# A change to a kernel

A Trainium2 kernel in raw Bass for eight cores. Each change is traced through the code before it is run; then its result is given, and at the end why.

## The inputs

From the reference program:

~~~python
kernel_name = 'mk_seq_postln_d1_jaxref_1024_720e92'
def setup_inputs(seed: int = 0):
    np.random.seed(seed)
    _w = jnp.asarray
    def _L0_attn_setup():
        import jax, jax.numpy as jnp
        import numpy as np
        EPS_LAM = 1e-08
        LN_EPS = 1e-05
        def _linear_recurrence(lam, values):
            B, T, D = values.shape
            a = jnp.broadcast_to(lam[None, None, :], (B, T, D))
            def combine(e1, e2):
                a1, b1 = e1
                a2, b2 = e2
                return (a1 * a2, a2 * b1 + b2)
            _, h = jax.lax.associative_scan(combine, (a, values), axis=1)
            return h
        key = jax.random.key(seed)
        ks = jax.random.split(key, 8)
        B, T, D = (8, 8192, 1024)
        x = jax.random.normal(ks[0], (B, T, D), dtype=jnp.float32)
        log_lambda_raw = jax.random.normal(ks[1], (D,), dtype=jnp.float32) * 0.5 - 1.0
        Wb = jax.random.normal(ks[2], (D, D), dtype=jnp.float32) / np.sqrt(D)
        bb = jnp.zeros((D,), dtype=jnp.float32)
        Wc = jax.random.normal(ks[3], (D, D), dtype=jnp.float32) / np.sqrt(D)
        bc = jnp.zeros((D,), dtype=jnp.float32)
        gamma = jnp.ones((D,), dtype=jnp.float32)
        beta = jnp.zeros((D,), dtype=jnp.float32)
        return {'x': x, 'log_lambda_raw': log_lambda_raw, 'Wb': Wb, 'bb': bb, 'Wc': Wc, 'bc': bc, 'gamma': gamma, 'beta': beta}
    _L0_attn_in = _L0_attn_setup()
    def _L0_ffn_setup():
        import jax, jax.numpy as jnp
        import numpy as np
        INT8_MAX = 127.0
        def _absmax_scale(x, axes):
            amax = jnp.max(jnp.abs(x), axis=axes, keepdims=True)
            return jnp.maximum(amax, 1e-12) / INT8_MAX
        key = jax.random.key(seed)
        k1, k2 = jax.random.split(key)
        lhs = jax.random.normal(k1, (4, 8192, 1024), dtype=jnp.float32)
        rhs = jax.random.normal(k2, (1024, 1024), dtype=jnp.float32)
        return {'lhs': lhs, 'rhs': rhs}
    _L0_ffn_in = _L0_ffn_setup()
    _d = {
        "L0_attn_x": _L0_attn_in["x"],
        "L0_attn_log_lambda_raw": _L0_attn_in["log_lambda_raw"],
        "L0_attn_Wb": _L0_attn_in["Wb"],
        "L0_attn_bb": _L0_attn_in["bb"],
        "L0_attn_Wc": _L0_attn_in["Wc"],
        "L0_attn_bc": _L0_attn_in["bc"],
        "L0_attn_gamma": _L0_attn_in["gamma"],
        "L0_attn_beta": _L0_attn_in["beta"],
        "L0_ffn_rhs": _L0_ffn_in["rhs"],
    }
    _x0 = _d["L0_attn_x"]
    _d["L0_attn_x"] = jax.random.normal(jax.random.fold_in(jax.random.key(seed), 1), (8, 8192, 1024), dtype=_x0.dtype)
    del _x0
    return _d
~~~

## The kernel

This version passes the check below.

~~~python
import contextlib
import numpy as np
import concourse.bass as bass
import concourse.mybir as mybir
from concourse.bass_utils import run_bass_kernel_spmd
F32 = mybir.dt.float32
BF16 = mybir.dt.bfloat16
AF = mybir.ActivationFunctionType
OP = mybir.AluOpType
AX = mybir.AxisListType
C23 = 12582912.0
C52 = 6755399441055744.0
LN_EPS = 1e-5
D = 1024
NDT = D // 128
CT = 256
def build_nc(T=8192):
    NT = T // 128
    NCH = T // CT
    NH = 2 * NCH
    nc = bass.Bass("TRN2", target_bir_lowering=False)
    xd = nc.dram_tensor("x", [T, D], F32, kind="ExternalInput")
    xTd = nc.dram_tensor("xT", [NH, 128, 4 * CT], F32, kind="ExternalInput")
    wbTd = nc.dram_tensor("wbT", [4, 128, NDT * 256], F32, kind="ExternalInput")
    wcTd = nc.dram_tensor("wcT", [D, D], F32, kind="ExternalInput")
    rhsTd = nc.dram_tensor("rhsT", [D, D], F32, kind="ExternalInput")
    lrd = nc.dram_tensor("lraw", [128, NDT], F32, kind="ExternalInput")
    bbd = nc.dram_tensor("bb", [128, NDT], F32, kind="ExternalInput")
    bcd = nc.dram_tensor("bc", [D], F32, kind="ExternalInput")
    gad = nc.dram_tensor("gamma", [D], F32, kind="ExternalInput")
    bed = nc.dram_tensor("beta", [D], F32, kind="ExternalInput")
    yd = nc.dram_tensor("y", [T, D], F32, kind="ExternalOutput")
    with contextlib.ExitStack() as stk:
        E = stk.enter_context
        def sbt(name, shape, dt=F32):
            return E(nc.sbuf_tensor(name, shape, dt))
        def sems(names):
            return [E(nc.semaphore(n)) for n in names.split()]
        wbh = sbt("wbh", [128, NDT * D], BF16)
        wbl = sbt("wbl", [128, NDT * D], BF16)
        wsh = sbt("wsh", [128, 7 * 4 * 512], BF16)
        wsl = sbt("wsl", [128, 7 * 4 * 512], BF16)
        qrs = sbt("qrs", [128, NDT * D], BF16)
        gam = sbt("gam", [128, D])
        bet = sbt("bet", [128, D])
        bcr = sbt("bcr", [128, D])
        csr = sbt("csr", [128, D])
        XT = [sbt(f"XT{i}", [128, 4 * CT]) for i in range(2)]
        xh = sbt("xh", [128, NDT * CT], BF16)
        xl = sbt("xl", [128, NDT * CT], BF16)
        gS = sbt("gS", [128, NDT * CT])
        car = sbt("car", [128, NDT])
        Sb = [sbt(f"Sb{i}", [128, 512]) for i in range(2)]
        ah = sbt("ah", [128, 7 * 512], BF16)
        al = sbt("al", [128, 7 * 512], BF16)
        pool = sbt("pool", [128, 8 * D])
        qb = [sbt(f"qb{i}", [128, D], BF16) for i in range(2)]
        qT = [sbt(f"qT{i}", [128, D], BF16) for i in range(2)]
        junk = sbt("junk", [128, D], BF16)
        idf = sbt("idf", [128, 128])
        small = sbt("small", [128, 64])
        stats = [sbt(f"stats{p}", [128, 32]) for p in range(4)]
        def pl(i, n=1):
            return pool[:, i * D:(i + n) * D]
        X = [pl(0), pl(1)]
        Z = [pl(2), pl(3), pl(4), pl(5)]
        Tb, Aq = pl(6), pl(7)
        def xrow(i):
            return X[i % 2] if i < NT - 2 else XT[i % 2][:]
        def zt(i):
            return Z[i % 4] if i < NT - 2 else (xh, xl)[i % 2][:].bitcast(F32)
        ST = [pl(2 * n, 2) for n in range(4)]
        RS = [csr[:], Z[2], Z[3], Tb, Aq, csr[:], Z[2], Z[3]]
        WT = [qrs[:].bitcast(F32)[:, i * 2048:(i + 1) * 2048] for i in range(2)]
        G = gS[:].rearrange("p (k t) -> p k t", k=NDT)
        def gq(tile, half):
            return G[:, half * 4:half * 4 + 4, tile * 128:tile * 128 + 128]
        def blocks(t):
            return t.rearrange("p (k t) -> p k t", k=4)
        def piece(w, r):
            return blocks(w[:, r * 512:(r + 1) * 512])
        PSRC = [gq(0, 0), blocks(Sb[0][:]), gq(0, 1), blocks(Sb[1][:]), gq(0, 1), gq(1, 0), gq(1, 1)]
        WP = [2, 4, 0, 5, 1, 3, 6]
        def wcomb(w, m, k):
            return w[:, (m * 4 + k) * 512:(m * 4 + k + 1) * 512]
        def wcombs(w, m0, m1, k):
            return w[:].rearrange("p (m k f) -> p m k f", m=7, k=4)[:, m0:m1, k, :]
        def col(o, w=1):
            return small[:, o:o + w]
        lamc, omc, bbc, nbb, csc, ics = (col(8 * j, 8) for j in range(6))
        wS, wN, cxc, i127, eps, ncx = (col(48 + j) for j in range(6))
        u12 = col(56, 4)
        SCI = {nm: j for j, nm in enumerate(
            ("szn0", "szn1", "mu1", "be1", "sq1", "va1", "rs1", "sr1", "mu2", "be2", "sq2", "va2", "rs2",
             "nm2", "am", "sro", "ivs", "sr2", "mu3", "be3", "sq3", "va3", "rs3", "nm3"))}
        def sc(i, nm):
            o = SCI[nm]
            return stats[i % 4][:, o:o + 1]
        ps1 = [E(nc.psum_tensor(f"psa{i}", [128, 512], F32)) for i in range(3)]
        ps2 = [E(nc.psum_tensor(f"psb{i}", [128, 512], F32)) for i in range(3)]
        ps3 = [E(nc.psum_tensor(f"psc{i}", [128, 512], F32)) for i in range(2)]
        ld_lam, ld_bb, ld_g, ld_be, ld_bc = sems("ld_lam ld_bb ld_g ld_be ld_bc")
        ld_wb = sems("ld_wb0 ld_wb1 ld_wb2 ld_wb3 ld_wb4")
        ld_wc = sems("ld_wc0 ld_wc1 ld_wc2 ld_wc3")
        ld_r = sems("ld_r0 ld_r1 ld_r2 ld_r3 ld_r4 ld_r5 ld_r6 ld_r7")
        ld_xT = sems("ld_xT0 ld_xT1")
        ld_x = sems("ld_x0 ld_x1")
        st_y = sems("st_y0 st_y1 st_y2 st_y3")
        g_iota, v_id, v_set, a_lam, v_om, a_wh, v_wl = sems("g_iota v_id v_set a_lam v_om a_wh v_wl")
        a_sc, v_T, a_cr, a_cs, v_cr, v_cs2 = sems("a_sc v_T a_cr a_cs v_cr v_cs2")
        a_bb, p_bc, v_bc = sems("a_bb p_bc v_bc")
        v_mx, v_cs, a_rA, a_rq, p_cs, a_csr = sems("v_mx v_cs a_rA a_rq p_cs a_csr")
        ld_rT = sems("ld_rT0 ld_rT1")
        a_xh, g_xl, p_m1, v_scan, v_car, v_S, a_ph, g_pl = sems("a_xh g_xl p_m1 v_scan v_car v_S a_ph g_pl")
        g_xc, g_xb, p_m2, v_z, v_s1, v_t, a_s1, v_r1 = sems("g_xc g_xb p_m2 v_z v_s1 v_t a_s1 v_r1")
        v_s2, a_s2, a_nm2, a_n2, v_am, a_A, v_q = sems("v_s2 a_s2 a_nm2 a_n2 v_am a_A v_q")
        ld_qT = sems("ld_qT0 ld_qT1")
        p_m3, v_t3, v_r2, v_s3, a_s3, a_nm3, a_y = sems("p_m3 v_t3 v_r2 v_s3 a_s3 a_nm3 a_y")
        def quarter(w, n, k0=0, k1=NDT):
            return w[:].rearrange("p (k f) -> p k f", k=NDT)[:, k0:k1, n * 256:(n + 1) * 256]
        def stq(n, k0=0, k1=NDT):
            return ST[n].rearrange("p (k f) -> p k f", k=NDT)[:, k0:k1, :]
        with nc.Block() as blk:
            @blk.sync
            def _(e):
                def load_xT(m):
                    if m >= 2:
                        e.wait_ge(a_xh, m - 1)
                        e.wait_ge(g_xl, m - 1)
                    e.dma_start(XT[m % 2][:], xTd.ap()[m]).then_inc(ld_xT[m % 2], 16)
                def load_x(i):
                    if i >= NT - 2:
                        e.wait_ge(a_xh, i + 1)
                        e.wait_ge(g_xl, i + 1)
                        e.wait_ge(g_xc, i - 1)
                    elif i >= 2:
                        e.wait_ge(v_r1, i - 1)
                    else:
                        wc_gone(0)
                    e.dma_start(xrow(i), bass.AP(xd, i * 128 * D, [[D, 128], [1, D]])).then_inc(ld_x[i % 2], 16)
                def load_wc(n):
                    e.wait_ge(v_wl, n + 1)
                    e.dma_start(ST[n].rearrange("p (k f) -> p k f", k=2),
                                bass.AP(wcTd, n * 128 * D, [[D, 128], [512 * D, 2], [1, D]])).then_inc(ld_wc[n], 16)
                def wc_gone(n):
                    e.wait_ge(a_cr, 2 * n + 2)
                    e.wait_ge(v_T, 4 * n + 4)
                    e.wait_ge(v_cr, 2 * n + 2)
                def load_r(j):
                    if 1 <= j < 5:
                        wc_gone(2 + (j - 1) // 2)
                    elif j >= 5:
                        e.wait_ge(a_rq, j - 4)
                    e.dma_start(RS[j], bass.AP(rhsTd, j * 128 * D, [[D, 128], [1, D]])).then_inc(ld_r[j], 16)
                def turn_r(j):
                    if j == 0:
                        e.wait_ge(a_cs, 4)
                        e.wait_ge(v_cs2, 4)
                    e.wait_ge(a_rq, j + 1)
                    e.dma_start_transpose(qrs[:].rearrange("p (k f) -> p k f", k=NDT)[:, :, j * 128:(j + 1) * 128],
                                          qT[j % 2][:]).then_inc(ld_rT[j % 2], 16)
                def turn_q(i):
                    if i >= 2:
                        e.wait_ge(p_m3, 2 * (i - 2) + 2)
                    else:
                        e.wait_ge(ld_rT[i], 64)
                    e.wait_ge(v_q, i + 1)
                    e.dma_start_transpose(qT[i % 2][:].rearrange("p (k f) -> p k f", k=NDT),
                                          qb[i % 2][:]).then_inc(ld_qT[i % 2], 16)
                def store_y(i):
                    e.wait_ge(a_y, i + 1)
                    e.dma_start(bass.AP(yd, i * 128 * D, [[D, 128], [1, D]]), zt(i)).then_inc(st_y[i % 4], 16)
                load_xT(0)
                e.dma_start(ST[0][:, 0:1024], wbTd.ap()[0, :, 0:1024]).then_inc(ld_wb[0], 16)
                e.dma_start(ST[0][:, 1024:2048], wbTd.ap()[0, :, 1024:2048]).then_inc(ld_wb[4], 16)
                load_xT(1)
                for n in range(1, 4):
                    e.dma_start(ST[n], wbTd.ap()[n]).then_inc(ld_wb[n], 16)
                load_xT(2)
                load_xT(3)
                for n in range(4):
                    load_wc(n)
                load_r(0)
                load_xT(4)
                load_xT(5)
                e.dma_start(bcr[:], bass.AP(bcd, 0, [[0, 128], [1, D]])).then_inc(ld_bc, 16)
                load_x(0)
                e.dma_start(bet[:], bass.AP(bed, 0, [[0, 128], [1, D]])).then_inc(ld_be, 16)
                load_x(1)
                load_r(1)
                load_r(2)
                load_r(3)
                load_r(4)
                e.dma_start(gam[:], bass.AP(gad, 0, [[0, 128], [1, D]])).then_inc(ld_g, 16)
                for j in range(3):
                    turn_r(j)
                    load_r(5 + j)
                turn_r(3)
                turn_r(4)
                for c in range(NCH - 1):
                    load_x(2 * c + 2)
                    if c == NCH - 2:
                        load_x(NT - 1)
                    if c == 0:
                        turn_r(5)
                    if c + 3 < NCH:
                        load_xT(2 * c + 6)
                    if c == 0:
                        turn_r(6)
                    if c + 3 < NCH:
                        load_xT(2 * c + 7)
                    if c == 0:
                        turn_r(7)
                    if c:
                        store_y(2 * c - 2)
                    turn_q(2 * c)
                    if c:
                        store_y(2 * c - 1)
                    if c < NCH - 2:
                        load_x(2 * c + 3)
                    turn_q(2 * c + 1)
                turn_q(NT - 2)
                store_y(NT - 4)
                turn_q(NT - 1)
                for i in range(NT - 3, NT):
                    store_y(i)
                for r in range(4):
                    e.wait_ge(st_y[r], 16 * (NT // 4))
            @blk.gpsimd
            def _(e):
                e.iota(idf[:], [[1, 128]], channel_multiplier=0,
                       allow_small_or_imprecise_dtypes=True).then_inc(g_iota, 1)
                e.iota(junk[:, 0:128], [[0, 128]], channel_multiplier=1,
                       allow_small_or_imprecise_dtypes=True).then_inc(g_iota, 1)
                def x_lo(m):
                    c, h = m // 2, m % 2
                    e.wait_ge(a_xh, m + 1)
                    if c >= 2:
                        e.wait_ge(p_m1, 4 * c)
                    hi, lo = (ah, al) if c == 0 else (xh, xl)
                    e.tensor_tensor(lo[:, h * 1024:(h + 1) * 1024], XT[m % 2][:],
                                    hi[:, h * 1024:(h + 1) * 1024], OP.subtract).then_inc(g_xl, 1)
                def g_lo(c, r):
                    e.wait_ge(a_ph, 7 * c + r + 1)
                    e.tensor_tensor(piece(al, r), PSRC[r], piece(ah, r), OP.subtract).then_inc(g_pl, 1)
                def x_bc(i):
                    e.wait_ge(ld_x[i % 2], 16 * (i // 2 + 1))
                    if i < 2:
                        e.wait_ge(a_cr, 4)
                        e.wait_ge(v_T, 8)
                        e.wait_ge(v_cr, 4)
                        e.wait_ge(v_bc, 2)
                    elif i < 4:
                        e.wait_ge(a_rq, i + 5)
                    if i >= NT - 2:
                        e.wait_ge(p_m1, 4 * NCH)
                    elif i >= 4:
                        e.wait_ge(st_y[i % 4], 16 * (i // 4))
                    e.tensor_tensor(zt(i), xrow(i), bcr[:], OP.add).then_inc(g_xc, 1)
                def x_beta(i):
                    e.wait_ge(g_xc, i + 1)
                    if i == 0:
                        e.wait_ge(ld_be, 16)
                    e.tensor_tensor(xrow(i), xrow(i), bet[:], OP.add).then_inc(g_xb, 1)
                for m in range(4):
                    x_lo(m)
                for r in range(7):
                    g_lo(0, r)
                x_bc(0)
                x_bc(1)
                x_beta(0)
                x_beta(1)
                for c in range(NCH - 1):
                    for r in range(3):
                        g_lo(c + 1, r)
                    if c + 2 < NCH:
                        x_lo(2 * c + 4)
                    g_lo(c + 1, 3)
                    g_lo(c + 1, 4)
                    if c + 2 < NCH:
                        x_lo(2 * c + 5)
                    g_lo(c + 1, 5)
                    g_lo(c + 1, 6)
                    for i in (2 * c + 2, 2 * c + 3):
                        x_bc(i)
                        x_beta(i)
            @blk.tensor
            def _(e):
                def mm1(c, g):
                    n = 4 * c + g
                    b = n % 3
                    hi, lo = (ah, al) if c == 0 else (xh, xl)
                    if g == 0:
                        e.wait_ge(a_xh, 2 * c + 1)
                    if n >= 3:
                        e.wait_ge(v_scan, 2 * (n - 3) + 2)
                    idx = 0
                    for t, (wt, xt) in enumerate(((wbh, hi), (wbl, hi), (wbh, lo))):
                        if t == 1 and c == 0:
                            e.wait_ge(v_wl, g + 1)
                        if t == 2 and g == 0:
                            e.wait_ge(g_xl, 2 * c + 2)
                        for kk in range(NDT):
                            if t == 0 and kk % 4 == 0 and c == 0:
                                e.wait_ge(a_wh, 1 + kk // 4 if g == 0 else g + 2)
                            if t == 0 and kk == 4 and g == 0:
                                e.wait_ge(a_xh, 2 * c + 2)
                            for jo in range(2):
                                j = 2 * g + jo
                                ins = e.matmul(ps1[b][:, jo * CT:(jo + 1) * CT],
                                               wt[:, kk * D + j * 128: kk * D + (j + 1) * 128],
                                               xt[:, kk * CT:(kk + 1) * CT],
                                               start=(idx == 0), stop=(idx == 47))
                                idx += 1
                    ins.then_inc(p_m1, 1)
                def bias_row(h):
                    idx = 0
                    for u, m, us in (((qT[0], 2, 2), (qT[1], 0, 4)), ((qT[0], 3, 2), (junk, 1, 6)))[h]:
                        e.wait_ge(a_bb, 4 * us)
                        for t, (uo, wt) in enumerate(((0, wsh), (512, wsh), (0, wsl))):
                            for kk in range(4):
                                if m == 2 and t == 0:
                                    e.wait_ge(a_cr, 2 * kk + 2)
                                if m == 2 and t == 2:
                                    e.wait_ge(v_cr, 2 * kk + 1)
                                if m == 0 and t == 2:
                                    e.wait_ge(v_cr, 2 * kk + 2)
                                if m == 3 and t == 0:
                                    e.wait_ge(a_cs, kk + 1)
                                if m == 3 and t == 2:
                                    e.wait_ge(v_cs2, kk + 1)
                                ins = e.matmul(ps3[h][:], u[:, uo + kk * 128:uo + (kk + 1) * 128],
                                               wcomb(wt, m, kk), start=(idx == 0), stop=(idx == 23))
                                idx += 1
                    ins.then_inc(p_bc, 1)
                def scale_row():
                    e.wait_ge(v_cs, 16)
                    e.wait_ge(v_bc, 2)
                    e.wait_ge(v_id, 1)
                    for j in range(NDT):
                        ins = e.transpose(ps3[j // 4][:, (j % 4) * 128:(j % 4 + 1) * 128],
                                          csc[:, j:j + 1].broadcast_to([128, 128]), idf[:])
                    ins.then_inc(p_cs, 1)
                def prod(c, r):
                    bank = ps2[(0, 1, 2, 0, 1, 0, 2)[r]]
                    if c or r >= 3:
                        e.wait_ge(v_z, 8 * c + (-1, -3, 0, 1, 2, 4, 3)[r])
                    e.wait_ge(a_ph, 7 * c + r + 1)
                    idx = 0
                    for t, (gt, wt) in enumerate(((ah, wsh), (ah, wsl), (al, wsh))):
                        if t == 2:
                            e.wait_ge(g_pl, 7 * c + r + 1)
                        for kk in range(4):
                            ins = e.matmul(bank[:], gt[:, r * 512 + kk * 128:r * 512 + (kk + 1) * 128],
                                           wcomb(wt, WP[r], kk),
                                           start=(idx == 0 and r in (0, 1, 2, 6)),
                                           stop=(idx == 11), skip_group_check=True)
                            idx += 1
                    ins.then_inc(p_m2, 1)
                def mm3(i, h, ps=ps3):
                    if i == 0:
                        e.wait_ge(a_csr, h + 1)
                        e.wait_ge(ld_rT[0], 64)
                        e.wait_ge(ld_rT[1], 64)
                    elif i == NT - 3:
                        e.wait_ge(v_scan, 8 * NCH)
                    elif i > NT - 3:
                        e.wait_ge(v_t3, 2 * (i - 2) + h + 1)
                    else:
                        e.wait_ge(v_t3, 2 * (i - 1) + h + 1)
                    e.wait_ge(ld_qT[i % 2], 16 * (i // 2 + 1))
                    for kk in range(NDT):
                        ins = e.matmul(ps[h][:], qT[i % 2][:, kk * 128:(kk + 1) * 128],
                                       qrs[:, kk * D + h * 512: kk * D + (h + 1) * 512],
                                       start=(kk == 0), stop=(kk == NDT - 1))
                    ins.then_inc(p_m3, 1)
                for g in range(4):
                    mm1(0, g)
                for g in range(3):
                    mm1(1, g)
                bias_row(0)
                prod(0, 0)
                bias_row(1)
                for c in range(NCH - 1):
                    if c:
                        mm1(c + 1, 3)
                        prod(c, 0)
                    prod(c, 1)
                    prod(c, 2)
                    if c == 0:
                        mm1(1, 3)
                    if c:
                        mm3(2 * c - 2, 0)
                        mm3(2 * c - 2, 1)
                    prod(c, 3)
                    prod(c, 4)
                    if c:
                        mm3(2 * c - 1, 0)
                        mm3(2 * c - 1, 1)
                    prod(c, 5)
                    prod(c, 6)
                    if c + 2 < NCH:
                        mm1(c + 2, 0)
                        mm1(c + 2, 1)
                        if c == 0:
                            scale_row()
                        mm1(c + 2, 2)
                for r in range(7):
                    prod(NCH - 1, r)
                for i in range(NT - 4, NT):
                    mm3(i, 0, ps1 if i % 2 else ps3)
                    mm3(i, 1, ps1 if i % 2 else ps3)
            @blk.vector
            def _(e):
                def w_lo(n):
                    e.wait_ge(a_wh, n + 2)
                    e.tensor_tensor(quarter(wbl, n), stq(n), quarter(wbh, n), OP.subtract).then_inc(v_wl, 1)
                def wc_sums(n):
                    b, t, om = ST[n], WT[n % 2], omc[:, n:n + 1]
                    e.wait_ge(a_sc, n + 1)
                    if n >= 2:
                        e.wait_ge(a_cs, n - 1)
                        e.wait_ge(v_cs2, n - 1)
                    e.scalar_tensor_tensor(t[:, 0:512], b[:, 512:1024], om, b[:, 1536:2048],
                                           OP.mult, OP.subtract).then_inc(v_T, 1)
                    e.wait_ge(v_T, 4 * n + 1)
                    e.scalar_tensor_tensor(t[:, 1024:1536], b[:, 0:512], om, t[:, 0:512],
                                           OP.mult, OP.subtract).then_inc(v_T, 1)
                    e.wait_ge(v_T, 4 * n + 2)
                    e.tensor_tensor(t[:, 512:1024], b[:, 1536:2048], t[:, 1024:1536], OP.subtract).then_inc(v_T, 1)
                    e.tensor_tensor(t[:, 1536:2048], b[:, 1024:1536], t[:, 1024:1536], OP.subtract).then_inc(v_T, 1)
                def wc_lo_raw(n):
                    e.wait_ge(a_cr, 2 * n + 2)
                    e.scalar_tensor_tensor(wcomb(wsl, 2, n), ST[n][:, 0:512], omc[:, n:n + 1], wcomb(wsh, 2, n),
                                           OP.mult, OP.subtract).then_inc(v_cr, 1)
                    e.tensor_tensor(wcombs(wsl, 0, 2, n), ST[n][:, D:2 * D].rearrange("p (m f) -> p m f", m=2),
                                    wcombs(wsh, 0, 2, n), OP.subtract).then_inc(v_cr, 1)
                def wc_lo_sum(n):
                    e.wait_ge(a_cs, n + 1)
                    e.wait_ge(v_T, 4 * n + 4)
                    e.tensor_tensor(wcombs(wsl, 3, 7, n), WT[n % 2].rearrange("p (m f) -> p m f", m=4),
                                    wcombs(wsh, 3, 7, n), OP.subtract).then_inc(v_cs2, 1)
                def bc_add(h):
                    e.wait_ge(p_bc, h + 1)
                    if h == 0:
                        e.wait_ge(ld_bc, 16)
                    e.tensor_tensor(bcr[:, h * 512:(h + 1) * 512], ps3[h][:],
                                    bcr[:, h * 512:(h + 1) * 512], OP.add).then_inc(v_bc, 1)
                def rhs_max(j):
                    e.wait_ge(ld_r[j], 16)
                    e.tensor_reduce(csc[:, j:j + 1], RS[j], AX.X, OP.max,
                                    apply_absolute_value=True).then_inc(v_mx, 1)
                    e.wait_ge(v_mx, j + 1)
                    e.tensor_scalar(csc[:, j:j + 1], csc[:, j:j + 1], 1e-12, i127, OP.max, OP.mult).then_inc(v_cs, 1)
                    e.wait_ge(v_cs, 2 * j + 1)
                    e.reciprocal(ics[:, j:j + 1], csc[:, j:j + 1]).then_inc(v_cs, 1)
                def scan(n):
                    c, g = n // 4, n % 4
                    e.wait_ge(p_m1, n + 1)
                    if c:
                        e.wait_ge(a_ph, 7 * c - 1 + g // 2)
                        e.wait_ge(g_pl, 7 * c - 1 + g // 2)
                        e.wait_ge(v_car, c)
                    for jo in range(2):
                        j = 2 * g + jo
                        e.tensor_tensor_scan(gS[:, j * CT:(j + 1) * CT],
                                             lamc[:, j:j + 1].broadcast_to([128, CT]),
                                             ps1[n % 3][:, jo * CT:(jo + 1) * CT],
                                             car[:, j:j + 1] if c else nbb[:, j:j + 1],
                                             OP.mult, OP.add).then_inc(v_scan, 1)
                def carry(c):
                    e.wait_ge(v_scan, 8 * c + 8)
                    e.tensor_copy(car[:].unsqueeze(2), G[:, :, CT - 1:CT]).then_inc(v_car, 1)
                def sum1(c):
                    e.wait_ge(v_scan, 8 * c + 8)
                    e.tensor_tensor(blocks(Sb[0][:]), gq(1, 0), gq(1, 1), OP.add).then_inc(v_S, 1)
                def sum2(c):
                    e.wait_ge(v_S, 4 * c + 1)
                    e.tensor_tensor(blocks(Sb[1][:]), blocks(Sb[0][:]), gq(0, 0), OP.subtract).then_inc(v_S, 1)
                    e.wait_ge(v_car, c + 1)
                    e.tensor_tensor(gq(1, 0), gq(1, 0), gq(0, 0), OP.subtract).then_inc(v_S, 1)
                def sum4(c):
                    e.wait_ge(v_S, 4 * c + 2)
                    e.wait_ge(a_ph, 7 * c + 3)
                    e.wait_ge(g_pl, 7 * c + 3)
                    e.tensor_tensor(gq(0, 1), gq(0, 1), blocks(Sb[1][:]), OP.subtract).then_inc(v_S, 1)
                def evac(c, n):
                    r, bank, tile, half = ((0, 0, 0, 0), (1, 1, 1, 1), (2, 2, 0, 0), (3, 0, 0, 1), (4, 1, 0, 1),
                                           (5, 0, 1, 0), (5, 0, 1, 1), (6, 2, 1, 0))[n]
                    i = 2 * c + tile
                    e.wait_ge(p_m2, 7 * c + r + 1)
                    zh = zt(i)[:, half * 512:(half + 1) * 512]
                    if n in (0, 1, 3, 5):
                        e.wait_ge(g_xc, i + 1)
                        e.tensor_tensor(zh, ps2[bank][:], zh, OP.add).then_inc(v_z, 1)
                    else:
                        e.wait_ge(v_z, 8 * c + (0, 0, 1, 0, 4, 0, 2, 6)[n])
                        e.scalar_tensor_tensor(zh, ps2[bank][:], 1.0, zh, OP.mult, OP.add,
                                               accum_out=sc(i, f"szn{half}")).then_inc(v_z, 1)
                def mean_bias(mu, be, vsem, n):
                    e.wait_ge(vsem, n)
                    e.scalar_tensor_tensor(be, mu, mu, eps, OP.mult, OP.subtract, reverse1=True).then_inc(vsem, 1)
                def norm1_t(i):
                    if i == 0:
                        e.wait_ge(a_rq, 4)
                    e.wait_ge(v_z, 8 * (i // 2) + (8 if i % 2 else 5))
                    e.tensor_scalar(sc(i, "mu1"), sc(i, "szn0"), sc(i, "szn1"), -1.0 / D,
                                    OP.add, OP.mult).then_inc(v_s1, 1)
                    mean_bias(sc(i, "mu1"), sc(i, "be1"), v_s1, 2 * i + 1)
                    if i == 0:
                        e.wait_ge(ld_g, 16)
                    e.scalar_tensor_tensor(Tb, zt(i), sc(i, "mu1"), gam[:], OP.add, OP.mult).then_inc(v_t, 1)
                def norm1_r(i):
                    e.wait_ge(v_t, i + 1)
                    e.wait_ge(a_s1, 3 * i + 3)
                    e.wait_ge(g_xb, i + 1)
                    e.scalar_tensor_tensor(zt(i), Tb, sc(i, "rs1"), xrow(i), OP.mult, OP.add,
                                           accum_out=sc(i, "sr1")).then_inc(v_r1, 1)
                    e.wait_ge(v_r1, i + 1)
                    e.tensor_scalar(sc(i, "mu2"), sc(i, "sr1"), -1.0 / D, None, OP.mult).then_inc(v_s2, 1)
                    mean_bias(sc(i, "mu2"), sc(i, "be2"), v_s2, 2 * i + 1)
                def absmax(i):
                    e.wait_ge(a_n2, i + 1)
                    e.tensor_reduce(sc(i, "am"), zt(i), AX.X, OP.max, apply_absolute_value=True).then_inc(v_am, 1)
                    e.wait_ge(v_am, 3 * i + 1)
                    e.tensor_scalar(sc(i, "sro"), sc(i, "am"), 1e-12, i127, OP.max, OP.mult).then_inc(v_am, 1)
                    e.wait_ge(v_am, 3 * i + 2)
                    e.reciprocal(sc(i, "ivs"), sc(i, "sro")).then_inc(v_am, 1)
                def q_round(i):
                    e.wait_ge(a_A, i + 1)
                    if i >= 2:
                        e.wait_ge(ld_qT[i % 2], 16 * (i // 2))
                    e.tensor_scalar(qb[i % 2][:], Aq, cxc, None, OP.subtract).then_inc(v_q, 1)
                def mm3_evac(i, ps=ps3):
                    t = Tb if i < NT - 4 else wbl[:, 0:2 * D].bitcast(F32)
                    if i == NT - 4:
                        e.wait_ge(p_m1, 4 * NCH)
                    for h in range(2):
                        e.wait_ge(p_m3, 2 * i + h + 1)
                        if h == 0:
                            e.wait_ge(v_am, 3 * i + 2)
                            e.wait_ge(a_csr, 2)
                        e.scalar_tensor_tensor(t[:, h * 512:(h + 1) * 512], ps[h][:], sc(i, "sro"),
                                               csr[:, h * 512:(h + 1) * 512], OP.mult, OP.mult).then_inc(v_t3, 1)
                    e.wait_ge(v_t3, 2 * i + 2)
                    e.wait_ge(a_A, i + 1)
                    e.scalar_tensor_tensor(zt(i), t, 1.0, zt(i), OP.mult, OP.add,
                                           accum_out=sc(i, "sr2")).then_inc(v_r2, 1)
                    e.wait_ge(v_r2, i + 1)
                    e.tensor_scalar(sc(i, "mu3"), sc(i, "sr2"), -1.0 / D, None, OP.mult).then_inc(v_s3, 1)
                    mean_bias(sc(i, "mu3"), sc(i, "be3"), v_s3, 2 * i + 1)
                e.memset(wS, 1.0).then_inc(v_set, 1)
                e.memset(i127, 127.0).then_inc(v_set, 1)
                e.memset(eps, LN_EPS).then_inc(v_set, 1)
                e.wait_ge(v_set, 3)
                e.reciprocal(i127, i127).then_inc(v_set, 1)
                e.tensor_scalar(wS, wS, C52, C52, OP.add, OP.subtract).then_inc(v_set, 1)
                e.wait_ge(v_set, 5)
                e.tensor_scalar(wN, wS, -1.0, 1.0, OP.mult, OP.add).then_inc(v_set, 1)
                e.tensor_scalar(cxc, wS, C52, C23, OP.mult, OP.bypass).then_inc(v_set, 1)
                e.wait_ge(v_set, 7)
                e.scalar_tensor_tensor(cxc, wN, C23, cxc, OP.mult, OP.add).then_inc(v_set, 1)
                e.wait_ge(v_set, 8)
                e.tensor_scalar(ncx, cxc, -1.0, None, OP.mult).then_inc(v_set, 1)
                e.wait_ge(g_iota, 2)
                e.tensor_tensor(idf[:], idf[:], junk[:, 0:128], OP.is_equal).then_inc(v_id, 1)
                w_lo(0)
                e.wait_ge(a_lam, 1)
                e.tensor_scalar(omc, lamc, -1.0, 1.0, OP.mult, OP.add).then_inc(v_om, 1)
                w_lo(1)
                e.wait_ge(v_om, 1)
                e.tensor_scalar(ics, omc, 1e-30, None, OP.max).then_inc(v_om, 1)
                e.wait_ge(v_om, 2)
                e.reciprocal(ics, ics).then_inc(v_om, 1)
                e.wait_ge(v_om, 3)
                e.wait_ge(ld_bb, 16)
                e.tensor_tensor(bbc, bbc, ics, OP.mult).then_inc(v_om, 1)
                e.wait_ge(v_om, 4)
                e.tensor_scalar(nbb, bbc, -1.0, None, OP.mult).then_inc(v_om, 1)
                e.wait_ge(v_om, 5)
                e.tensor_tensor(u12, bbc[:, 0:4], bbc[:, 4:8], OP.add).then_inc(v_om, 1)
                w_lo(2)
                e.wait_ge(v_om, 6)
                e.wait_ge(v_id, 1)
                e.wait_ge(v_set, 9)
                scan(0)
                w_lo(3)
                scan(1)
                wc_sums(0)
                scan(2)
                scan(3)
                carry(0)
                sum1(0)
                sum2(0)
                wc_lo_raw(0)
                wc_sums(1)
                sum4(0)
                wc_lo_raw(1)
                wc_lo_raw(2)
                wc_lo_sum(0)
                wc_lo_raw(3)
                scan(4)
                wc_sums(2)
                bc_add(0)
                wc_lo_sum(1)
                wc_sums(3)
                scan(5)
                wc_lo_sum(2)
                scan(6)
                wc_lo_sum(3)
                rhs_max(0)
                scan(7)
                rhs_max(1)
                bc_add(1)
                carry(1)
                sum1(1)
                evac(0, 0)
                sum2(1)
                rhs_max(2)
                evac(0, 1)
                rhs_max(3)
                evac(0, 2)
                rhs_max(4)
                evac(0, 3)
                sum4(1)
                evac(0, 4)
                norm1_t(0)
                norm1_r(0)
                rhs_max(5)
                evac(0, 5)
                evac(0, 6)
                rhs_max(6)
                absmax(0)
                evac(0, 7)
                rhs_max(7)
                norm1_t(1)
                q_round(0)
                norm1_r(1)
                scan(8)
                absmax(1)
                scan(9)
                q_round(1)
                scan(10)
                for c in range(1, NCH - 1):
                    a, b = 2 * c, 2 * c + 1
                    scan(4 * c + 7)
                    carry(c + 1)
                    sum1(c + 1)
                    evac(c, 0)
                    sum2(c + 1)
                    evac(c, 1)
                    evac(c, 2)
                    mm3_evac(a - 2)
                    evac(c, 3)
                    sum4(c + 1)
                    evac(c, 4)
                    norm1_t(a)
                    norm1_r(a)
                    mm3_evac(a - 1)
                    evac(c, 5)
                    evac(c, 6)
                    absmax(a)
                    evac(c, 7)
                    if c + 2 == NCH:
                        break
                    norm1_t(b)
                    q_round(a)
                    norm1_r(b)
                    scan(4 * c + 8)
                    absmax(b)
                    scan(4 * c + 9)
                    q_round(b)
                    scan(4 * c + 10)
                evac(NCH - 1, 0)
                norm1_t(NT - 3)
                q_round(NT - 4)
                evac(NCH - 1, 1)
                norm1_r(NT - 3)
                evac(NCH - 1, 2)
                evac(NCH - 1, 3)
                absmax(NT - 3)
                evac(NCH - 1, 4)
                norm1_t(NT - 2)
                q_round(NT - 3)
                norm1_r(NT - 2)
                evac(NCH - 1, 5)
                evac(NCH - 1, 6)
                evac(NCH - 1, 7)
                absmax(NT - 2)
                norm1_t(NT - 1)
                q_round(NT - 2)
                mm3_evac(NT - 4)
                norm1_r(NT - 1)
                mm3_evac(NT - 3, ps1)
                absmax(NT - 1)
                q_round(NT - 1)
                mm3_evac(NT - 2)
                mm3_evac(NT - 1, ps1)
            @blk.scalar
            def _(e):
                def x_hi(m):
                    c, h = m // 2, m % 2
                    e.wait_ge(ld_xT[m % 2], 16 * (m // 2 + 1))
                    if c >= 2:
                        e.wait_ge(p_m1, 4 * c)
                    hi = ah if c == 0 else xh
                    e.copy(hi[:, h * 1024:(h + 1) * 1024], XT[m % 2][:]).then_inc(a_xh, 1)
                def w_hi(n):
                    if n == 0:
                        for k0 in (0, 4):
                            e.wait_ge(ld_wb[k0], 16)
                            e.copy(quarter(wbh, 0, k0, k0 + 4), stq(0, k0, k0 + 4)).then_inc(a_wh, 1)
                    else:
                        e.wait_ge(ld_wb[n], 16)
                        e.copy(quarter(wbh, n), stq(n)).then_inc(a_wh, 1)
                def wc_scale(n):
                    e.wait_ge(ld_wc[n], 16)
                    if n == 0:
                        e.wait_ge(v_om, 1)
                    e.activation(ST[n][:, D:2 * D], ST[n][:, D:2 * D], AF.Copy,
                                 scale=omc[:, n + 4:n + 5]).then_inc(a_sc, 1)
                def wc_hi_raw(n):
                    e.wait_ge(a_sc, n + 1)
                    e.copy(wcombs(wsh, 0, 2, n), ST[n][:, D:2 * D].rearrange("p (m f) -> p m f", m=2)).then_inc(a_cr, 1)
                    e.activation(wcomb(wsh, 2, n), ST[n][:, 0:512], AF.Copy, scale=omc[:, n:n + 1]).then_inc(a_cr, 1)
                def bb_parts(n):
                    u, dst = ((bbc[:, 0:4], qT[0]), (bbc[:, 4:8], qT[1]), (u12, junk))[n]
                    if n == 0:
                        e.wait_ge(v_om, 6)
                        e.wait_ge(v_id, 1)
                    for j in range(4):
                        e.activation(dst[:, j * 128:(j + 1) * 128], idf[:], AF.Identity,
                                     bias=u[:, j:j + 1], scale=0.0).then_inc(a_bb, 1)
                    for j in range(4):
                        e.wait_ge(a_bb, 8 * n + j + 1)
                        e.activation(dst[:, 512 + j * 128:512 + (j + 1) * 128], dst[:, j * 128:(j + 1) * 128],
                                     AF.Identity, bias=u[:, j:j + 1], scale=-1.0).then_inc(a_bb, 1)
                def wc_hi_sum(n):
                    e.wait_ge(v_T, 4 * n + 4)
                    e.copy(wcombs(wsh, 3, 7, n), WT[n % 2].rearrange("p (m f) -> p m f", m=4)).then_inc(a_cs, 1)
                def g_hi(c, r):
                    if c:
                        e.wait_ge(p_m2, 7 * (c - 1) + r + 1)
                    elif r == 0:
                        e.wait_ge(p_m1, 4)
                    if r == 0:
                        e.wait_ge(v_scan, 8 * c + 4)
                    elif r in (2, 6):
                        e.wait_ge(v_scan, 8 * c + 8)
                    else:
                        e.wait_ge(v_S, 4 * c + {1: 1, 3: 2, 5: 3, 4: 4}[r])
                    e.copy(piece(ah, r), PSRC[r]).then_inc(a_ph, 1)
                def rhs_A(j):
                    e.wait_ge(v_cs, 2 * j + 2)
                    e.activation(RS[j], RS[j], AF.Identity, bias=cxc, scale=ics[:, j:j + 1]).then_inc(a_rA, 1)
                def rhs_q(j):
                    e.wait_ge(a_rA, j + 1)
                    if j < 2:
                        e.wait_ge(p_bc, 2)
                    else:
                        e.wait_ge(ld_rT[j % 2], 16 * (j // 2))
                    e.activation(qT[j % 2][:], RS[j], AF.Identity, bias=ncx, scale=1.0).then_inc(a_rq, 1)
                def rstd(i, t, vsem, asem):
                    sq, be, va, rs = (sc(i, x + t) for x in ("sq", "be", "va", "rs"))
                    e.wait_ge(asem, 3 * i + 1)
                    e.wait_ge(vsem, 2 * i + 2)
                    e.activation(va, sq, AF.Ln, bias=be, scale=1.0 / D).then_inc(asem, 1)
                    e.wait_ge(asem, 3 * i + 2)
                    e.activation(rs, va, AF.Exp, bias=0.0, scale=-0.5).then_inc(asem, 1)
                def norm1(i):
                    e.wait_ge(v_z, 8 * (i // 2) + (8 if i % 2 else 5))
                    e.activation(junk[:], zt(i), AF.Square, accum_out=sc(i, "sq1")).then_inc(a_s1, 1)
                    rstd(i, "1", v_s1, a_s1)
                def norm2(i):
                    e.wait_ge(v_r1, i + 1)
                    e.activation(junk[:], zt(i), AF.Square, accum_out=sc(i, "sq2")).then_inc(a_s2, 1)
                    rstd(i, "2", v_s2, a_s2)
                    e.wait_ge(a_s2, 3 * i + 3)
                    e.activation(sc(i, "nm2"), sc(i, "mu2"), AF.Copy, scale=sc(i, "rs2")).then_inc(a_nm2, 1)
                    e.wait_ge(a_nm2, i + 1)
                    e.activation(zt(i), zt(i), AF.Identity, bias=sc(i, "nm2"),
                                 scale=sc(i, "rs2")).then_inc(a_n2, 1)
                def scale_q(i):
                    e.wait_ge(a_n2, i + 1)
                    e.wait_ge(v_am, 3 * i + 3)
                    if i:
                        e.wait_ge(v_q, i)
                    else:
                        e.wait_ge(a_rq, 5)
                    e.activation(Aq, zt(i), AF.Identity, bias=cxc, scale=sc(i, "ivs")).then_inc(a_A, 1)
                def norm3(i):
                    e.wait_ge(v_r2, i + 1)
                    e.activation(junk[:], zt(i), AF.Square, accum_out=sc(i, "sq3")).then_inc(a_s3, 1)
                    rstd(i, "3", v_s3, a_s3)
                    e.wait_ge(a_s3, 3 * i + 3)
                    e.activation(sc(i, "nm3"), sc(i, "mu3"), AF.Copy, scale=sc(i, "rs3")).then_inc(a_nm3, 1)
                    e.wait_ge(a_nm3, i + 1)
                    e.activation(zt(i), zt(i), AF.Identity, bias=sc(i, "nm3"),
                                 scale=sc(i, "rs3")).then_inc(a_y, 1)
                e.dma_start(lamc, lrd.ap()).then_inc(ld_lam, 16)
                e.dma_start(bbc, bbd.ap()).then_inc(ld_bb, 16)
                x_hi(0)
                e.wait_ge(ld_lam, 16)
                e.activation(lamc, lamc, AF.Sigmoid).then_inc(a_lam, 1)
                w_hi(0)
                x_hi(1)
                w_hi(1)
                w_hi(2)
                x_hi(2)
                w_hi(3)
                x_hi(3)
                wc_scale(0)
                wc_hi_raw(0)
                wc_scale(1)
                wc_hi_sum(0)
                wc_hi_raw(1)
                for r in range(4):
                    g_hi(0, r)
                wc_scale(2)
                wc_hi_raw(2)
                bb_parts(0)
                wc_scale(3)
                wc_hi_raw(3)
                bb_parts(1)
                wc_hi_sum(1)
                for r in range(4, 7):
                    g_hi(0, r)
                bb_parts(2)
                wc_hi_sum(2)
                wc_hi_sum(3)
                rhs_A(0)
                rhs_A(1)
                x_hi(4)
                x_hi(5)
                g_hi(1, 0)
                rhs_q(0)
                g_hi(1, 1)
                rhs_A(2)
                rhs_q(1)
                g_hi(1, 2)
                rhs_A(3)
                rhs_q(2)
                g_hi(1, 3)
                rhs_A(4)
                rhs_q(3)
                norm1(0)
                g_hi(1, 4)
                rhs_q(4)
                norm2(0)
                rhs_A(5)
                g_hi(1, 5)
                rhs_A(6)
                rhs_q(5)
                scale_q(0)
                g_hi(1, 6)
                rhs_A(7)
                rhs_q(6)
                norm1(1)
                rhs_q(7)
                norm2(1)
                scale_q(1)
                e.wait_ge(p_cs, 1)
                e.wait_ge(a_rq, 6)
                for h in range(2):
                    e.copy(csr[:, h * 512:(h + 1) * 512], ps3[h][:]).then_inc(a_csr, 1)
                for c in range(1, NCH - 1):
                    a, b = 2 * c, 2 * c + 1
                    if c + 2 < NCH:
                        x_hi(2 * c + 4)
                        x_hi(2 * c + 5)
                    for r in range(4):
                        g_hi(c + 1, r)
                    norm1(a)
                    norm3(a - 2)
                    g_hi(c + 1, 4)
                    norm2(a)
                    g_hi(c + 1, 5)
                    scale_q(a)
                    g_hi(c + 1, 6)
                    norm1(b)
                    norm3(a - 1)
                    norm2(b)
                    scale_q(b)
                norm1(NT - 2)
                norm2(NT - 2)
                scale_q(NT - 2)
                norm1(NT - 1)
                norm3(NT - 4)
                norm2(NT - 1)
                scale_q(NT - 1)
                for i in range(NT - 3, NT):
                    norm3(i)
    return nc
def kernel(L0_attn_x, L0_attn_log_lambda_raw, L0_attn_Wb, L0_attn_bb,
           L0_attn_Wc, L0_attn_bc, L0_attn_gamma, L0_attn_beta, L0_ffn_rhs):
    B, T, _ = L0_attn_x.shape
    nc = build_nc(T=T)
    nc.finalize()
    def quarters(w):
        return np.ascontiguousarray(np.asarray(w).T.reshape(NDT, 128, 4, 256).transpose(2, 1, 0, 3)).reshape(4, 128, -1)
    def halves(x):
        x = x.reshape(T // CT, CT, 2, 4, 128).transpose(0, 2, 4, 3, 1)
        return np.ascontiguousarray(x).reshape(T // CT * 2, 128, 4 * CT)
    base = {
        "wbT": quarters(L0_attn_Wb),
        "wcT": np.ascontiguousarray(np.asarray(L0_attn_Wc).T),
        "rhsT": np.ascontiguousarray(np.asarray(L0_ffn_rhs).T),
        "lraw": np.ascontiguousarray(np.asarray(L0_attn_log_lambda_raw).reshape(NDT, 128).T),
        "bb": np.ascontiguousarray(np.asarray(L0_attn_bb).reshape(NDT, 128).T),
        "bc": np.ascontiguousarray(np.asarray(L0_attn_bc)),
        "gamma": np.ascontiguousarray(np.asarray(L0_attn_gamma)),
        "beta": np.ascontiguousarray(np.asarray(L0_attn_beta)),
    }
    x = np.asarray(L0_attn_x)
    in_maps = [dict(base, x=np.ascontiguousarray(x[b]), xT=halves(x[b]))
               for b in range(B)]
    res = run_bass_kernel_spmd(nc, in_maps, core_ids=list(range(B)))
    return np.stack([np.asarray(res.results[b]["y"]) for b in range(B)], axis=0)
~~~

## The check

Each version is built for the chip and then run in the instruction-level simulator with its race detector on. The run must end, and the outputs must be finite and agree with the reference within bounds. A version can fail by a data race, a semaphore race, a deadlock, NaN or inf, wrong values, a read of memory that it has not written, or a refusal by the build. The simulator fills memory that was never written with NaN and refuses most reads of bytes that still belong to an earlier tile.

## Change 1, to the kernel above

~~~diff
--- before.py
+++ after.py
@@ -357,6 +357,10 @@
                                            stop=(idx == 11), skip_group_check=True)
                             idx += 1
                     ins.then_inc(p_m2, 1)
+                def fill(n):
+                    e.wait_ge(v_scan, 12)
+                    for _ in range(n):
+                        e.matmul(ps1[2][:], wbh[:, 0:128], wbh[:, 0:512], start=True, stop=True)
                 def mm3(i, h, ps=ps3):
                     if i == 0:
                         e.wait_ge(a_csr, h + 1)
@@ -380,6 +384,8 @@
                     mm1(1, g)
                 bias_row(0)
                 prod(0, 0)
+                mm1(1, 3)
+                fill(24)
                 bias_row(1)
                 for c in range(NCH - 1):
                     if c:
@@ -388,7 +394,7 @@
                     prod(c, 1)
                     prod(c, 2)
                     if c == 0:
-                        mm1(1, 3)
+                        fill(18)
                     if c:
                         mm3(2 * c - 2, 0)
                         mm3(2 * c - 2, 1)
~~~

### Trace

1. Hunks.
   - Hunk 1 adds `fill(n)` to the tensor queue. It waits `v_scan` 12, then issues n matmuls into all of `ps1[2]` from `wbh`, with start and stop both true and no increment.
   - Hunk 2 moves `mm1(1, 3)` up, after `prod(0, 0)`, and adds `fill(24)` before `bias_row(1)`.
   - Hunk 3 puts `fill(18)` where `mm1(1, 3)` stood, after `prod(0, 2)`.

2. Operands of `fill`. The stationary operand is `wbh[:, 0:128]` and the moving one `wbh[:, 0:512]`, both bf16 in SBUF. The output is [128, 512] fp32, which is 2048 bytes, one bank. The Trainium skill's PSUM page limits one matmul output to one bank of 512 fp32, so the shape is legal. `wbh` is written only by `w_hi`, whose increments end at `a_wh` 5. `mm1(0, 3)` waits `g + 2` = 5 on this queue, so the bytes are written. No later line writes `wbh`; the tail reuses `wbl`.

3. Who else touches `ps1[2]`? Trips with n % 3 = 2 are n = 2, 5, 8 and so on. Before the fills, n = 5 is `mm1(1, 1)`, read by `scan(5)`. Each scan adds 2, so `scan(5)` brings `v_scan` to 12. Only the vector queue increments it, in order. The new wait therefore closes the read before the overwrite, and it is the same number `mm1(2, 0)` uses: 2 * (8 - 3) + 2 = 12.

4. Could fill data reach a result? The next reader of the bank is `scan(8)`, waiting `p_m1` 9, raised by the last matmul of `mm1(2, 0)`, after both fills in the queue. The skill's TensorE page states that MATMULs start and complete in program order. The first matmul of `mm1(2, 0)` has start true, clearing the bits of the whole bank. The second column half, with start false, then overwrites. Nothing of the fill survives. Each fill group opens and closes in one matmul, so no accumulation there is interrupted; `mm1(1, 3)` uses bank 7 % 3 = 1.

5. Does the moved `mm1(1, 3)` still have its inputs? n = 7 waits `v_scan` 10, which is `scan(4)`, the last reader of `ps1[1]`. Its `xh` and `xl` waits (`a_xh` 3 and 4, `g_xl` 4) were passed in `mm1(1, 0)`.

6. Can the earlier waits deadlock? The tensor queue now needs `scan(5)` before `bias_row(1)`.
   - Vector work up to `scan(5)` includes `bc_add(0)` (`p_bc` 1, from `bias_row(0)`, already issued), `wc_sums(3)` (`a_sc` 4, `a_cs` 2, `v_cs2` 2) and `scan(5)` itself (`p_m1` 6, `a_ph` 6, `g_pl` 6).
   - On scalar, `wc_hi_sum(1)` and `g_hi(0, 4)`, `g_hi(0, 5)` precede every `p_bc` 2 wait. They need `v_T`, `v_S` and `p_m1` 4.
   - On gpsimd, `g_lo(0, 5)` needs `a_ph` 6 only.
   - None of these needs `bias_row(1)` or `prod(0, 1)`, so there is no cycle. Loads of wc wait on `v_wl`, also earlier.

7. `bias_row(1)` then needs `a_bb` 24, `a_cs` 4, `v_cs2` 4. `wc_lo_sum(3)` follows `scan(6)`, which wants `p_m1` 7 and `a_ph` 7. All of that is available.

8. What did the old position imply? `p_m1` 8 used to come after `bias_row(1)`, `prod(0, 1)` and `prod(0, 2)`. Its waiters are these:
   - `x_hi(4)`, `x_hi(5)` and `x_lo(4)`, `x_lo(5)` overwrite `xh` and `xl`, read only by `mm1`.
   - `scan(7)` overwrites `gS`, guarded by `a_ph` 7 and `g_pl` 7.

   Behind them, `rhs_q(0)` rewrites `qT[0]` under its own `p_bc` 2, which also precedes the first square into `junk`. `bc_add(1)` waits `p_bc` 2. `g_hi(1, r)` waits `p_m2` r + 1 before rewriting `ah`. Each reuse carries its own wait.

9. `prod(0, 1)` has no wait for its wsh combination 4; it leans on the `a_cs` and `v_cs2` waits in `bias_row(1)`, still ahead of it. `fill(18)` finds its wait already met, and bank 2 of `ps1` is still idle.

10. Weighing: no fault was found. The riskiest access is the fill's overwrite of `ps1[2]`, closed by `e.wait_ge(v_scan, 12)` before it and by the start matmul of `mm1(2, 0)` after it. The forecast is that the version should pass, the fills being work whose result is discarded.

Verdict before the run: it passes the check (chance of passing: 94 in 100).

### Result

The version passed the check.

## Why change 1 passed

A near version failed with a data race:

~~~text
RaceCondition: Single-core race (core 0)
WRITE(ah) without proper synchronization with prior op READ(ah) which is PE instruction #444, but this WRITE is only synchronized with PE instructions through #420.
Prior Instruction I-2203 :  PE Matmult out=[dt.float32@psa2_set:[[512, 128], [1, 512]]] in=[dt.bfloat16@wsh_set:[[14336, 128], [1, 512]], dt.bfloat16@ah_set:[[3584, 128], [1, 128]]] start_tensor_calc=True stop_tensor_calc=True tile_size=(128, 128) tile_position=(0, 0) 
Current Instruction I-17282 : ACT TensorCopy out=[dt.bfloat16@ah_set:[[3584, 128], [1, 512]]] in=[dt.float32@gS_set:[[2048, 128], [256, 4], [1, 128]]]  update:S[a_ph]++1
~~~

From that version to this one:

~~~diff
--- before.py
+++ after.py
@@ -361,5 +361,5 @@
                     e.wait_ge(v_scan, 12)
                     for _ in range(n):
-                        e.matmul(ps1[2][:], ah[:, 0:128], wsh[:, 0:512], start=True, stop=True)
+                        e.matmul(ps1[2][:], wbh[:, 0:128], wbh[:, 0:512], start=True, stop=True)
                 def mm3(i, h, ps=ps3):
                     if i == 0:
~~~

The weak place is that `fill` increments nothing, so another engine can learn that its reads have ended only from a later increment on the tensor queue, such as `p_bc` 2 from `bias_row(1)`. The line `e.matmul(ps1[2][:], wbh[:, 0:128], wbh[:, 0:512], start=True, stop=True)` is safe because `wbh` is written only by `w_hi`; `mm1(0, 3)` has already waited `a_wh` 5, and nothing rewrites it later.

The near version read `ah[:, 0:128]`, part of piece 0, which scalar rewrites in `g_hi(1, 0)`. Scalar had passed `p_m1` 8 in `x_hi(4)` and `p_m2` 1. Counting matmuls, eight `mm1` calls give 384, `bias_row(0)` 24 and `prod(0, 0)` 12: 420, ending with `mm1(1, 3)`. `fill(24)` ends at 444. These are the message's two numbers, so I-2203 is very likely the last of the 24 fills. I-17282 copies from `gS` and, overlapping piece 0, is likely `g_hi(1, 0)`.

The output side is the same in both versions: `v_scan` 12 puts `scan(5)` before the overwrite, and `mm1(2, 0)` restarts the bank afterwards in the same queue; the TensorE page says matmuls complete in program order. The deciding rule, shown by message and code, is that, with no barrier between the two, an engine that rewrites bytes which another engine reads must first wait, directly or through a chain of waits, for an increment on a compute instruction or a drain of that engine that comes no earlier than its last read of them; in the near version scalar had not yet waited for one.

On a chip. No chip run of this version is shown, and a pass in the simulator leaves that open.

The trace in hindsight. The forecast was right. Step 2 decided it with "No later line writes `wbh`", and steps 3 and 4 closed the output bank: `scan(5)` makes `v_scan` 12, and `scan(8)` waits `p_m1` 9. Step 8 has one false phrase: `xh` and `xl` are "read only by `mm1`". In fact `x_lo` also reads `xh`, and `zt` uses both for the last two row tiles. The conclusion stands, since `mm1(1, 0)` waits `g_xl` 4 before `p_m1` 8 can rise. The pass settles, for the simulator, the deadlock question of step 6 and the moved `p_m1` 8 of step 8. No step rested on left-out lines.

To carry over. When filler matmuls without an increment are added, check that each operand is finally written before them and never rewritten later, or that some later increment on that queue guards the rewrite; check the output bank's previous reader and next start matmul as well.
